# A change to a kernel

A Trainium2 kernel in raw Bass. Each change is traced through the code before it is run; then its result is given, and at the end why.

## The inputs

From the reference program:

~~~python
kernel_name = 'mk_decoder_preln_d1_seqx_r4_b4bb73'
~~~

The reference program's inputs, by name, type and shape:

~~~text
x: float32 [4, 512, 256]
ctx_1024: float32 [4, 512, 256]
L0_attn_w_qkv: float32 [768, 256]
L0_attn_w_proj: float32 [256, 256]
L0_attn_b_proj: float32 [256]
L0_attn_rel_bias_table: float32 [32, 16]
L0_xattn_igate_kernel: float32 [768, 4]
L0_xattn_igate_bias: float32 [4]
L0_xattn_fgate_kernel: float32 [768, 4]
L0_xattn_fgate_bias: float32 [4]
L0_xattn_rms_scale: float32 [64]
L0_ffn_Wq: float32 [256, 256]
L0_ffn_bq: float32 [256]
L0_ffn_Wk: float32 [256, 256]
L0_ffn_bk: float32 [256]
L0_ffn_Wv: float32 [256, 256]
L0_ffn_bv: float32 [256]
L0_ffn_Wo: float32 [256, 256]
L0_ffn_bo: float32 [256]
L0_ffn_Wg: float32 [256, 8]
L0_ffn_bg: float32 [8]
L0_ffn_W1: float32 [8, 256, 1024]
L0_ffn_b1: float32 [8, 1024]
L0_ffn_W2: float32 [8, 1024, 256]
L0_ffn_b2: float32 [8, 256]
~~~

## The kernel

This version passes the check below. Parts that the changes do not touch are left out, as marked.

~~~python
from contextlib import ExitStack
import numpy as np
import concourse.bass as bass
from concourse import mybir
ALU = mybir.AluOpType
ACT = mybir.ActivationFunctionType
AX = mybir.AxisListType
F32 = mybir.dt.float32
F32R = mybir.dt.float32r
P = 128
BATCH, SEQ, CH = 4, 512, 256
TOKENS = BATCH * SEQ
TT = SEQ // P
CT = CH // P
HEADS, HD = 16, 16
# ... lines 16 to 20 left out
XH, XD = 4, 64
TRI = sum(SEQ - P * j for j in range(TT))
EXPERTS, HID = 8, 1024
# ... lines 24 to 37 left out
        self.sem, self.per = sem, per
    def wait(self, eng, turn, count):
        eng.wait_ge(self.sem, turn * self.per + count)
def build_layer(nc, x, ctx_in, w_qkv_t, w_proj_t, b_proj, rel_table, onehot, tri_mask,
                g_q, g_k, g_v, gate_bias, rms_scale,
                wq, bq, wk, bk, wv, bv, wo, bo, wg, bg, w1, b1, w2, b2, out):
    def scratch(name, shape):
        return nc.dram_tensor(f"scratch_{name}", shape, F32, kind="Internal")
    x2_dram = scratch("x2", (BATCH, TT, P, CH)).ap()
    base_dram = scratch("base", (BATCH, TT, P, CH)).ap()
    gate_dram = scratch("gate", (EXPERTS, TOKENS)).ap()
    with ExitStack() as whole:
        ps = whole.enter_context(nc.psum_tensor("ps", [P, 8, 512], F32))
        ident = whole.enter_context(nc.sbuf_tensor("ident", [P, P], F32))
        attention_part(nc, ps, ident, x, w_qkv_t, w_proj_t, b_proj, rel_table, onehot,
                       scratch("bias", (HEADS, 2 * SEQ)), scratch("qk", (BATCH, 2, 2, CH, SEQ)).ap(), x2_dram)
        with ExitStack() as late:
            x_half = late.enter_context(nc.sbuf_tensor("x_half", [P, 2, CT, TOKENS], F32R))
            w_raw = late.enter_context(nc.sbuf_tensor("w_raw", [P, 2, CT * HID], F32))
# ... lines 57 to 63 stand in the diff
    with ExitStack() as ctx:
        def sb(name, shape, dt=F32):
            return ctx.enter_context(nc.sbuf_tensor(name, shape, dt))
        def signal(name, per=1):
            sems.append(nc.alloc_semaphore(name))
            return Signal(sems[-1], per)
# ... lines 70 to 83 left out
        rstd = sb("rstd", [P, 2, TT])
# ... lines 85 to 96 left out
        setup_pool = signal("setup_pool")
# ... lines 98 to 102 left out
        tick = signal("tick")
# ... lines 104 to 108 left out
        ln_rstd = signal("ln_rstd", 2)
# ... lines 110 to 145 left out
        def steps_of_entries(fori, at_step):
            for step in range(AHEAD):
                at_step(0, step, True, False)
            with fori(0, BATCH - 1) as b:
# ... lines 150 to 153 left out
            for step in range(AHEAD, END):
                at_step(BATCH - 1, step, False, True)
# ... lines 156 to 160 left out
        def _(sp):
# ... lines 162 to 170 left out
            def store_halves(b, m):
                lo_done.wait(sp, b, m + 1)
                sp.sem_inc(tick.sem, 1)
# ... lines 174 to 176 left out
            def load_stacks(b, g):
                qk_stored[g // 2].wait(sp, b, 64)
                sp.sem_inc(tick.sem, 1)
# ... lines 180 to 184 left out
            def store_x2(b):
                x2_done.wait(sp, b, TT)
                sp.sem_inc(tick.sem, 1)
                sp.dma_start(x2_dram[b].rearrange("t p c -> p t c"), x2[:]).then_inc(x2_stored.sem, 16)
            def entry(b, first, last):
                scored.wait(sp, b, GROUP * TT)
                sp.sem_inc(tick.sem, 1)
# ... lines 192 to 194 left out
                if not last:
                    x_biased.wait(sp, b, 1)
                    sp.sem_inc(tick.sem, 1)
                    sp.dma_start(x_in[:], x[b + 1].rearrange("(t p) c -> p t c", p=P)).then_inc(x_loaded.sem, 16)
                scored.wait(sp, b, GROUP * TT * 2)
                sp.sem_inc(tick.sem, 1)
                load_stacks(b, 3)
                if not last:
                    for g in (0, 1):
# ... lines 204 to 206 left out
                        sp.sem_inc(tick.sem, 1)
# ... lines 208 to 212 left out
            sp.sem_inc(x2_stored.sem, 16)
            entry(0, True, False)
            with sp.Fori(1, BATCH - 1) as b:
                entry(b, False, False)
            entry(BATCH - 1, False, True)
            store_x2(BATCH - 1)
            sp.wait_ge(x2_stored.sem, 16 * (BATCH + 1))
        @block.gpsimd
        def _(pool):
            pool.memset(ident[:], 0.0).then_inc(setup_pool.sem, 1)
            pool.memset(flip[:], 0.0).then_inc(setup_pool.sem, 1)
            pool.wait_ge(setup_pool.sem, 2)
            pool.affine_select(out=ident[:], in_=ident[:], compare_op=ALU.not_equal, fill=1.0, base=0,
                               pattern=[[-1, P]], channel_multiplier=1).then_inc(setup_pool.sem, 1)
            pool.affine_select(out=flip[:], in_=flip[:], compare_op=ALU.not_equal, fill=1.0, base=-(P - 1),
                               pattern=[[1, P]], channel_multiplier=1).then_inc(setup_pool.sem, 1)
            pool.memset(eps[:], LN_EPS).then_inc(setup_pool.sem, 1)
            pool.memset(values[:], 0.0).then_inc(setup_pool.sem, 1)
            pool.wait_ge(setup_pool.sem, 6)
            pool.memset(values[:, :, :, HD:HD + 1], 1.0).then_inc(setup_pool.sem, 1)
# ... lines 233 to 236 left out
            with pool.Fori(0, BATCH) as b:
                for u in range(UNITS):
                    if u == X_UNIT:
# ... lines 240 to 242 left out
                        pool.sem_inc(tick.sem, 1)
                        pool.tensor_tensor(x2[:], x_in[:], b_row[:].unsqueeze(1).to_broadcast([P, TT, CH]), ALU.add) \
                            .then_inc(x_biased.sem, 1)
                    maxed.wait(pool, b, u + 1)
                    pool.sem_inc(tick.sem, 1)
                    pool.tensor_scalar(biased[:, u % 4, :], biased[:, u % 4, :], -1.0, row_max[:, u % 4:u % 4 + 1],
                                       ALU.mult, ALU.add).then_inc(shifted.sem, 1)
        @block.scalar
        def _(act):
            def rstd_of(b):
                ln_mv.wait(act, b, TT)
                act.activation(rstd[:, 0, :], mv[:, :, 1], ACT.Ln, bias=eps[:, 0:1]).then_inc(ln_rstd.sem, 1)
                ln_rstd.wait(act, b, 1)
                act.activation(rstd[:, 1, :], rstd[:, 0, :], ACT.Exp, scale=-0.5).then_inc(ln_rstd.sem, 1)
            def copy_xT(b, c):
                xT_ps.wait(act, b, c + 1)
                act.activation(xnT[:, c, :], ps[:, FRONT_BANK, :], ACT.Copy).then_inc(xT_done.sem, 1)
            def high_half(b, m, bank=FRONT_BANK):
# ... lines 261 to 263 left out
                act.activation(qk_hi[:, m % 2, :].rearrange("p (t q) -> p t q", t=TT), half_source(m, bank), ACT.Copy,
                               scale=HD ** -0.5 if m % 2 == 0 else 1.0).then_inc(hi_done.sem, 1)
            def at_step(b, step, first, last):
                pair = (step - T_LAG - 1) // 2
                if step % 2 == (T_LAG + 1) % 2 and 0 <= pair < UNITS // 2:
# ... lines 269 to 273 left out
                    act.activation(
                        probs[:, h % (2 * GROUP), :, t * P:(t + 2) * P].rearrange("p k (a q) -> p a k q", a=2),
                        ps[:, bank:bank + 2, :].rearrange("p a (k q) -> p a k q", k=TT), ACT.Exp, scale=-1.0) \
                        .then_inc(exped.sem, 1)
                if step == ATT_T_STEP + 1:
                    attT_ps.wait(act, b, 1)
                    act.activation(attT[:, 0, :], ps[:, FRONT_BANK, :], ACT.Copy).then_inc(attT_done.sem, 1)
                if not last:
                    if step == LN_STEP + TT + 1:
                        rstd_of(b + 1)
# ... lines 284 to 290 left out
            act.wait_ge(setup_pool.sem, 7)
            rstd_of(0)
# ... lines 293 to 302 left out
        def _(pe):
            pe.wait_ge(setup_pool.sem, 7)
# ... lines 305 to 309 left out
            def turn_x(b, c, bank=FRONT_BANK):
# ... lines 311 to 313 left out
                for t in range(TT):
                    mm = pe.transpose(ps[:, bank, t * P:(t + 1) * P], xn[:, t, c * P:(c + 1) * P], ident[:])
# ... lines 316 to 336 left out
            def at_step(b, step, first, last):
# ... lines 338 to 371 left out
                if step in ot_step:
                    g = ot_step[step]
                    out_copied.wait(pe, b, g + 1)
                    for t in range(TT):
                        mm = pe.transpose(ps[:, OUT_BANK, t * P:(t + 1) * P], out_t[:, t * P:(t + 1) * P], ident[:])
# ... lines 377 to 379 left out
                if step == ATT_T_STEP:
# ... lines 381 to 383 left out
                    for c in range(CT):
                        for t in range(TT):
                            mm = pe.transpose(ps[:, (FRONT_BANK, OUT_BANK)[c], t * P:(t + 1) * P],
                                              att[:, t, c * P:(c + 1) * P], ident[:])
# ... lines 388 to 409 left out
        def _(dve):
            def statistics(b, t):
# ... lines 412 to 415 left out
                if t >= 1:
                    ln_stats.wait(dve, b, t)
                    dve.sem_inc(tick.sem, 1)
                    dve.bn_aggr(mv[:, t - 1, :], stats[:, t - 1, :]).then_inc(ln_mv.sem, 1)
            def normalise(b, t):
                ln_rstd.wait(dve, b, 2)
                dve.tensor_scalar(xn[:, t, :], x_in[:, t, :], mv[:, t, 0:1], rstd[:, 1, t:t + 1],
# ... lines 423 to 436 left out
            def at_step(b, step, first, last):
                if step < UNITS:
# ... lines 439 to 444 left out
                    dve.sem_inc(tick.sem, 1)
                    at = (TT - 1 - t) * P
                    dve.tensor_tensor_reduce(out=biased[:, step % 4, :], in0=ps[:, SCORE_BANKS[step % 2], :],
                                             in1=strip[:, h, at:at + SEQ], scale=1.0, scalar=LOWEST,
                                             op0=ALU.add, op1=ALU.max, accum_out=row_max[:, step % 4:step % 4 + 1]) \
# ... lines 450 to 454 left out
                if step - FOLLOW in ot_step:
# ... lines 456 to 460 left out
                    dve.tensor_tensor(
                        att[:, :, g * GROUP * HD:(g + 1) * GROUP * HD].rearrange("p t (h d) -> p t h d", h=GROUP),
                        turned_out[:, :, :, 0:HD],
                        r_sum[:].unsqueeze(3).to_broadcast([P, TT, GROUP, HD]), ALU.mult).then_inc(att_done.sem, 1)
# ... lines 465 to 469 left out
                if step in (PROJ_STEP + 1, PROJ_STEP + 2):
# ... lines 471 to 473 left out
                    dve.tensor_tensor(x2[:, 2 * i:2 * i + 2, :],
                                      ps[:, (FRONT_BANK, OUT_BANK)[i], :].rearrange("p (t c) -> p t c", t=2),
                                      x2[:, 2 * i:2 * i + 2, :], ALU.add).then_inc(x2_done.sem, 2)
# ... lines 477 to 497 left out
class MixingEntry:
    def __init__(self, sb, signal, i):
        def sig(name, per=1):
            return signal(f"{name}{i}", per)
        self.i = i
        self.bank = [4 * i + k for k in range(4)]
# ... lines 504 to 514 left out
        self.rstd = sb(f"m_rstd{i}", [P, 2, TT])
# ... lines 516 to 522 left out
        self.lines = view(4 * SEQ).rearrange("p (a n) -> p a n", a=4)
        self.r_bc = view(XH * SEQ).rearrange("p (h n) -> p h n", h=XH)
        self.r_diag = view(XH * SEQ).rearrange("p (h j n) -> p h j n", h=XH, j=TT)
        self.decay = view(XH * TRI).rearrange("p (h n) -> p h n", h=XH)
        r_flat = self.r_bc.rearrange("p h n -> p (h n)")
# ... lines 528 to 544 left out
        self.ln_rstd = sig("m_ln_rstd", 2 * 2)
        self.ln_out = sig("m_ln_out", 2 * TT)
        self.ctxT_ps = sig("ctxT_ps", CT)
        self.ctxT_done = sig("ctxT_done", CT)
        self.xT_ps = sig("m_xT_ps", 2 * CT)
        self.xT_done = sig("m_xT_done", 2 * CT)
        self.gates_ps = sig("gates_ps", 1)
        self.gate_steps = sig("gate_steps", 3)
# ... lines 553 to 563 stand in the diff
        self.lin_oT_ps = sig("lin_oT_ps", XH)
        self.lin_oT_done = sig("lin_oT_done", XH)
        self.lin_out_ps = sig("lin_out_ps", XH)
        self.lin_out_done = sig("lin_out_done", XH)
        self.lin_steps = sig("lin_steps", 5)
        self.lin_sq_done = sig("lin_sq_done", 1)
# ... lines 570 to 590 left out
        self.xf_hi_done = sig("xf_hi_done", CT)
        self.xf_lo_done = sig("xf_lo_done", CT)
        self.logit_ps = sig("logit_ps", 1)
        self.soft_steps = sig("soft_steps", 6)
        self.soft_exp = sig("soft_exp", 1)
        self.gateT_ps = sig("gateT_ps", 1)
# ... lines 597 to 603 stand in the diff
    tri_at = [sum(SEQ - P * i for i in range(j)) for j in range(TT)]
    with ExitStack() as ctx:
        def sb(name, shape, dt=F32):
            return ctx.enter_context(nc.sbuf_tensor(name, shape, dt))
        def signal(name, per=1):
            return Signal(sems.enter_context(nc.semaphore(name)), per)
        w_ffn = sb("w_ffn", [P, 4, CT, CH])
        w_gate = sb("w_gate", [P, CT, EXPERTS])
        gate_raw = sb("gate_raw", [P, 3, CT, 2 * XH])
        gate_w = sb("gate_w", [P, 2, CT, F_ROW + XH])
        gate_col = sb("gate_col", [F_ROW + XH, 1])
        b_qk = sb("b_qk", [P, 2, CT])
# ... lines 616 to 621 stand in the diff
        gate_cols = ((0, slice(0, XH)), (XH, slice(F_ROW, F_ROW + XH)))
        halves = [MixingEntry(sb, signal, i) for i in range(2)]
        setup_loads = signal("m_setup_loads")
        setup_pool = signal("m_setup_pool")
        gate_loads = signal("gate_loads")
        gate_w_done = signal("gate_w_done")
        rms_done = signal("rms_done")
        tick = signal("m_tick")
        block = ctx.enter_context(nc.Block())
        @block.sync
        def _(sp):
            def load_x(s, pair):
                sp.dma_start(s.x_in[:], x2_dram[pair * 2 + s.i].rearrange("t p c -> p t c")).then_inc(s.x_loaded.sem, 16)
# ... lines 635 to 639 left out
                    sp.dma_start(s.lin_v[:, t, :, 0:XD],
                                 ctx_in[pair * 2 + s.i, t * P:(t + 1) * P, :].rearrange("p (h d) -> p h d", h=XH)) \
                        .then_inc(s.v_loaded.sem, 16)
            def turn(pair, last):
                for s in halves:
                    if not last:
# ... lines 646 to 660 stand in the diff
                        sp.sem_inc(tick.sem, 1)
                        load_values(s, pair + 1)
                    for s in halves:
                        s.x3_steps.wait(sp, pair, 3)
                        sp.sem_inc(tick.sem, 1)
                        load_x(s, pair + 1)
                for s in halves:
                    s.base_done.wait(sp, pair, 2)
                    sp.sem_inc(tick.sem, 1)
                    sp.dma_start(base_dram[pair * 2 + s.i].rearrange("t p c -> p t c"), s.base).then_inc(s.stored.sem, 16)
                for s in halves:
                    s.gateT_done.wait(sp, pair, 2)
                    sp.sem_inc(tick.sem, 1)
                    sp.dma_start(gate_dram.rearrange("e (b n) -> e b n", b=BATCH)[:, pair * 2 + s.i, :],
                                 s.gate_t[0:EXPERTS, :]).then_inc(s.stored.sem, 16)
            for s in halves:
                load_x(s, 0)
            for s in halves:
# ... lines 679 to 681 left out
            loads = [
                (tri[:], tri_mask), (bg_row, bg), (rms_row, rms_scale),
                (b_qk[:, 0, :], bq), (b_qk[:, 1, :], bk), (rows[:, 0, :], bv), (rows[:, 1, :], bo),
                (w_gate[:], wg.rearrange("(c p) n -> p c n", p=P))]
            loads += [(gate_col[at, :], gate_bias[col:col + XH, :]) for col, at in gate_cols]
            loads += [(w_ffn[:, i], w.rearrange("(c p) n -> p c n", p=P)) for i, w in enumerate((wq, wk, wv, wo))]
# ... lines 688 to 690 left out
            for s in halves:
                sp.sem_inc(s.stored.sem, 32)
                load_values(s, 0)
            sp.dma_start(w_raw[:, 0, :].rearrange("p (c n) -> p c n", c=CT),
                         w1[0].rearrange("(c p) n -> p c n", p=P)).then_inc(raw_loaded.sem, 16)
            sp.dma_start(w_raw[:, 1, :].rearrange("p (k n) -> p k n", k=HT),
                         w2[0].rearrange("(k p) n -> p k n", p=P)).then_inc(raw_loaded.sem, 16)
            with sp.Fori(0, PAIRS - 1) as pair:
                turn(pair, False)
            turn(PAIRS - 1, True)
            for s in halves:
                sp.wait_ge(s.stored.sem, 32 * (PAIRS + 1))
        @block.gpsimd
        def _(pool):
            pool.memset(eps[:, 0:1], LN_EPS).then_inc(setup_pool.sem, 1)
# ... lines 706 to 714 stand in the diff
                pool.tensor_tensor(gate_w[:, 1, :, at], gate_raw[:, 1, :, col:col + XH],
                                   gate_raw[:, 2, :, col:col + XH], ALU.add).then_inc(gate_w_done.sem, 1)
            pool.wait_ge(setup_loads.sem, 16 * SETUP_LOADS)
            pool.tensor_scalar(rms_row, rms_row, 1.0, None, ALU.add).then_inc(rms_done.sem, 1)
            with pool.Fori(0, PAIRS) as pair:
                for s in halves:
                    s.ln_out.wait(pool, pair, 2 * TT)
                    pool.tensor_tensor(s.xf0_bo, s.xn[:], rows[:, 1:2, :].to_broadcast([P, TT, CH]), ALU.add) \
                        .then_inc(s.xf0_biased.sem, 1)
                for s in halves:
                    s.xf_done.wait(pool, pair, TT)
# ... lines 726 to 742 stand in the diff
                    act.activation(s.ctxT[:, c, :], ps[:, s.bank[c], :], ACT.Copy).then_inc(s.ctxT_done.sem, 1)
# ... lines 744 to 762 stand in the diff
                    last = act.activation(s.decay[:, h, at:at + P], s.r_diag[:, h, j, :], ACT.Exp, bias=bias, scale=-1.0)
                    if j < TT - 1:
                        last = act.activation(s.decay[:, h, at + P:at + SEQ - P * j], s.r_bc[:, h, P * (j + 1):SEQ],
                                              ACT.Exp, bias=bias, scale=-1.0)
                    last.then_inc(s.decay_done.sem, 1)
            def square(s, pair):
                s.lin_steps.wait(act, pair, 4)
                act.activation(s.lin_sq, s.lin_h, ACT.Square).then_inc(s.lin_sq_done.sem, 1)
            def rms_factor(s, pair):
                s.lin_steps.wait(act, pair, 5)
                act.activation(s.tiny[:, 12, :], s.tiny[:, 11, :], ACT.Ln, bias=eps[:, 1:2], scale=1.0 / XD) \
                    .then_inc(s.lin_rs.sem, 1)
                s.lin_rs.wait(act, pair, 1)
                act.activation(s.tiny[:, 13, :], s.tiny[:, 12, :], ACT.Exp, scale=-0.5).then_inc(s.lin_rs.sem, 1)
# ... lines 777 to 781 left out
            def exps(s, pair):
                for t in range(TT):
                    s.maxed.wait(act, pair, 2 * t + 2)
                    act.activation(s.p[:, t, :], ps[:, s.bank[t], :], ACT.Exp, bias=s.tiny[:, 14, 4 + t:5 + t],
                                   scale=CH ** -0.5, accum_out=s.tiny[:, 14, 8 + t:9 + t]).then_inc(s.exped.sem, 1)
            def probs_copies(s, pair):
                for t in range(0, TT, 2):
                    s.pT_ps.wait(act, pair, t + 1)
                    act.activation(s.pT[:, :, t * P:(t + 1) * P], ps[:, s.bank[t], :].rearrange("p (k q) -> p k q", k=TT),
                                   ACT.Copy).then_inc(s.pT_done.sem, 1)
            def a_copy(s, pair):
                s.a_ps.wait(act, pair, 1)
                act.activation(s.aT[:, 0, :], ps[:, s.bank[0], :], ACT.Copy).then_inc(s.a_done.sem, 1)
            def xf_copies(s, pair):
                for c in range(CT):
                    s.xfT_ps.wait(act, pair, c + 1)
                    act.activation(s.xnT[:, c, :], ps[:, s.bank[c], :], ACT.Copy).then_inc(s.xfT_done.sem, 1)
            def gate_exps(s, pair):
                s.soft_steps.wait(act, pair, 3)
# ... lines 801 to 819 stand in the diff
                decays(b, pair, 2)
                square(a, pair)
                decays(b, pair, 3)
# ... lines 823 to 836 stand in the diff
                q_copies(b, pair)
                a_copy(a, pair)
                exps(b, pair)
                probs_copies(b, pair)
                xf_copies(a, pair)
# ... lines 842 to 846 left out
        def _(pe):
            def turn_rows(src, banks, done):
                for c in range(CT):
                    for t in range(TT):
                        mm = pe.transpose(ps[:, banks[c], t * P:(t + 1) * P], src[:, t, c * P:(c + 1) * P], ident[:])
# ... lines 852 to 868 left out
            def turn_output(s, pair, h):
# ... lines 870 to 872 left out
                for t in range(TT):
                    mm = pe.transpose(ps[:, s.bank[3], t * (XD + 1):(t + 1) * (XD + 1)],
                                      s.lin_oT[0:XD + 1, t * P:(t + 1) * P], ident[0:XD + 1, 0:XD + 1])
                mm.then_inc(s.lin_out_ps.sem, 1)
            def gates(s, pair):
# ... lines 878 to 888 stand in the diff
                for i, line in enumerate((1, 3)):
                    for t in range(TT):
                        mm = pe.transpose(ps[:, s.bank[3], 64 * i + t * XH:64 * i + (t + 1) * XH],
                                          s.lines[0:XH, line, t * P:(t + 1) * P], ident[0:XH, 0:XH])
                mm.then_inc(s.cols_ps.sem, 1)
            def mlstm(s, pair):
                s.cols_done.wait(pe, pair, 1)
                s.v_loaded.wait(pe, pair, 16 * TT)
                for h in range(XH + 1):
                    for j in range(TT):
                        if h < XH and h + j > 0:
                            lin_scores(s, pair, TT * h + j)
                        if h >= 1:
# ... lines 902 to 907 stand in the diff
                turn_rows(s.xn, s.bank[0:2], s.xT_ps)
            def qk_products(s, pair):
                s.xT_done.wait(pe, pair, 2 * CT)
                for i in range(2):
                    for c in range(CT):
# ... lines 913 to 935 left out
            def turn_probs(s, pair):
                for t in range(TT):
                    s.exped.wait(pe, pair, t + 1)
                    for k in range(TT):
                        mm = pe.transpose(ps[:, s.bank[t], k * P:(k + 1) * P], s.p[:, t, k * P:(k + 1) * P], ident[:])
# ... lines 941 to 967 left out
            def turn_gates(s, pair):
                s.soft_steps.wait(pe, pair, 6)
                exps = s.tiny[:, 2:4, :].rearrange("p a b -> p (a b)").rearrange("p (t e) -> p t e", t=TT)
                for t in range(TT):
                    mm = pe.transpose(ps[0:EXPERTS, s.bank[3], t * P:(t + 1) * P], exps[:, t, :], ident[:])
                mm.then_inc(s.gateT_ps.sem, 1)
            a, b = halves
            with pe.Fori(0, PAIRS) as pair:
                for s in halves:
                    s.ctx_loaded.wait(pe, pair, 16)
                    turn_rows(s.ctx_rows, s.bank[0:2], s.ctxT_ps)
                for s in halves:
                    s.ln_out.wait(pe, pair, TT)
                    s.gateT_done.wait(pe, pair, 1)
                    turn_rows(s.xn, s.bank[2:4], s.xT_ps)
                for s in halves:
# ... lines 984 to 993 stand in the diff
                v_products(a, pair)
                scores(a, pair)
                turn_probs(a, pair)
                turn_x(b, pair)
                qk_products(b, pair)
# ... lines 999 to 1012 left out
        def _(dve):
            def row_statistics(s, pair, phase, src):
                for t in range(TT):
                    dve.bn_stats(s.stats[:, t, :], src[:, t, :]).then_inc(s.ln_stats.sem, 1)
                for t in range(TT):
                    s.ln_stats.wait(dve, pair, TT * phase + t + 1)
                    dve.sem_inc(tick.sem, 1)
                    dve.bn_aggr(s.mv[:, t, :], s.stats[:, t, :]).then_inc(s.ln_mv.sem, 1)
            def normalise(s, pair, phase, src):
                s.ln_rstd.wait(dve, pair, 2 * phase + 2)
                for t in range(TT):
                    dve.tensor_scalar(s.xn[:, t, :], src[:, t, :], s.mv[:, t, 0:1], s.rstd[:, 1, t:t + 1],
# ... lines 1025 to 1029 left out
            def x_copy(s, pair, phase):
                s.xT_ps.wait(dve, pair, CT * phase + 2)
                dve.tensor_copy(s.xnT[:, 1, :], ps[:, s.bank[3 - 2 * phase], :]).then_inc(s.xT_done.sem, 1)
            def gate_inputs(s, pair):
                s.gates_ps.wait(dve, pair, 1)
                s.stored.wait(dve, pair, 32)
                dve.tensor_scalar(s.lines[0:XH, 1, :], ps[F_ROW:F_ROW + XH, s.bank[1], :],
                                  gate_col[F_ROW:F_ROW + XH, 0:1], None, ALU.add).then_inc(s.gate_steps.sem, 1)
                s.gate_steps.wait(dve, pair, 1)
                dve.scalar_tensor_tensor(out=s.lines[0:XH, 2, :], in0=s.lines[0:XH, 1, :], scalar=-1.0,
                                         in1=s.lines[0:XH, 1, :], op0=ALU.mult, op1=ALU.max) \
                    .then_inc(s.gate_steps.sem, 1)
            def gate_lines(s, pair):
                s.gate_acts.wait(dve, pair, 2)
                dve.scalar_tensor_tensor(out=s.lines[0:XH, 3, :], in0=s.lines[0:XH, 1, :], scalar=0.0,
                                         in1=s.lines[0:XH, 2, :], op0=ALU.min, op1=ALU.subtract) \
                    .then_inc(s.gate_steps.sem, 1)
                s.gate_steps.wait(dve, pair, 3)
                dve.tensor_tensor_scan(s.lines[0:XH, 0, :], s.lines[0:XH, 3, :], zeros[0:XH, :], 0.0,
                                       ALU.add, ALU.add).then_inc(s.line_steps.sem, 1)
                s.line_steps.wait(dve, pair, 1)
                dve.scalar_tensor_tensor(out=s.lines[0:XH, 1, :], in0=ps[0:XH, s.bank[1], :], scalar=gate_col[0:XH, 0:1],
                                         in1=s.lines[0:XH, 0, :], op0=ALU.add, op1=ALU.subtract) \
                    .then_inc(s.line_steps.sem, 1)
                s.line_steps.wait(dve, pair, 2)
                dve.tensor_tensor_scan(s.lines[0:XH, 2, :], s.lines[0:XH, 1, :], s.lines[0:XH, 1, :], LOWEST,
                                       ALU.max, ALU.max).then_inc(s.line_steps.sem, 1)
                s.line_steps.wait(dve, pair, 3)
                dve.tensor_tensor(s.lines[0:XH, 3, :], s.lines[0:XH, 0, :], s.lines[0:XH, 2, :], ALU.add) \
                    .then_inc(s.line_steps.sem, 1)
            def columns(s, pair):
                s.cols_ps.wait(dve, pair, 1)
# ... lines 1062 to 1072 stand in the diff
                s.decay_done.wait(dve, pair, n + 1)
                part = s.decay[:, h, tri_at[j]:tri_at[j] + width]
                dve.scalar_tensor_tensor(out=part, in0=ps[:, s.bank[n % 2], 0:width], scalar=XD ** -0.5,
                                         in1=part, op0=ALU.mult, op1=ALU.mult).then_inc(s.lin_weights.sem, 1)
            def divide(s, pair):
                s.lin_out_done.wait(dve, pair, XH)
# ... lines 1079 to 1082 left out
                dve.tensor_scalar(s.tiny[:, 15, :], s.tiny[:, 10, :], GATE_EPS, None, ALU.add) \
# ... lines 1084 to 1087 left out
                dve.tensor_tensor(s.lin_h, s.lin_out[:, :, :, 0:XD],
                                  s.tiny[:, 7, :].rearrange("p (t h) -> p t h", t=TT).unsqueeze(3)
                                  .to_broadcast([P, TT, XH, XD]), ALU.mult).then_inc(s.lin_steps.sem, 1)
            def sum_squares(s, pair):
                s.lin_sq_done.wait(dve, pair, 1)
                dve.tensor_reduce(s.tiny[:, 11, :], s.lin_sq.rearrange("p t h d -> p (t h) d"), AX.X, ALU.add) \
                    .then_inc(s.lin_steps.sem, 1)
            def scale_heads(s, pair):
                s.lin_rs.wait(dve, pair, 2)
                heads_of = s.lin_h.rearrange("p t h d -> p (t h) d")
                dve.tensor_tensor(heads_of, heads_of, s.tiny[:, 13, :].unsqueeze(2).to_broadcast([P, TT * XH, XD]),
                                  ALU.mult).then_inc(s.x3_steps.sem, 1)
                s.x3_steps.wait(dve, pair, 1)
                dve.tensor_tensor(heads_of, heads_of, rms_row.unsqueeze(1).to_broadcast([P, TT * XH, XD]), ALU.mult) \
                    .then_inc(s.x3_steps.sem, 1)
            def add_heads(s, pair):
                s.x3_steps.wait(dve, pair, 2)
                dve.tensor_tensor(s.x3[:], s.x_in[:], s.lin_h.rearrange("p t h d -> p t (h d)"), ALU.add) \
# ... lines 1106 to 1108 left out
            def k_copies(s, pair):
                for c in range(CT):
                    s.qk_ps.wait(dve, pair, CT + c + 1)
                    dve.tensor_scalar(s.k[:, c, :], ps[:, s.bank[c], :], b_qk[:, 1, c:c + 1], None, ALU.add) \
                        .then_inc(s.k_done.sem, 1)
            def v_copies(s, pair):
                for i in range(TT // 2):
                    s.v_ps.wait(dve, pair, i + 1)
                    dve.tensor_tensor(s.v[:, 2 * i:2 * i + 2, :], ps[:, s.bank[2 + i], :].rearrange("p (t c) -> p t c", t=2),
                                      rows[:, 0:1, :].to_broadcast([P, 2, CH]), ALU.add).then_inc(s.v_done.sem, 1)
# ... lines 1119 to 1135 left out
            def xf_rows(s, pair):
                s.xf0_biased.wait(dve, pair, 1)
                s.sum_done.wait(dve, pair, 1)
                for t in range(TT):
                    s.wo_ps.wait(dve, pair, t + 1)
                    dve.scalar_tensor_tensor(out=s.xn[:, t, :],
                                             in0=ps[:, s.bank[2 + t // 2], (t % 2) * CH:(t % 2 + 1) * CH],
                                             scalar=s.tiny[:, 14, 12 + t:13 + t], in1=s.xf0_bo[:, t, :],
                                             op0=ALU.mult, op1=ALU.add).then_inc(s.xf_done.sem, 1)
# ... lines 1145 to 1152 left out
            def gate_logits(s, pair):
                logits = s.tiny[:, 0:2, :].rearrange("p a b -> p (a b)").rearrange("p (t e) -> p t e", t=TT)
                s.logit_ps.wait(dve, pair, 1)
                dve.tensor_tensor(logits, ps[:, s.bank[2], 0:TT * EXPERTS].rearrange("p (t e) -> p t e", t=TT),
                                  bg_row.unsqueeze(1).to_broadcast([P, TT, EXPERTS]), ALU.add) \
# ... lines 1158 to 1161 left out
                dve.tensor_tensor(logits, logits, s.tiny[:, 4, 0:TT].unsqueeze(2).to_broadcast([P, TT, EXPERTS]),
                                  ALU.subtract).then_inc(s.soft_steps.sem, 1)
            def gate_softmax(s, pair):
                exps = s.tiny[:, 2:4, :].rearrange("p a b -> p (a b)").rearrange("p (t e) -> p t e", t=TT)
                s.soft_exp.wait(dve, pair, 1)
                dve.tensor_reduce(s.tiny[:, 5, 0:TT], exps, AX.X, ALU.add).then_inc(s.soft_steps.sem, 1)
# ... lines 1168 to 1170 left out
                dve.tensor_tensor(exps, exps, s.tiny[:, 6, 0:TT].unsqueeze(2).to_broadcast([P, TT, EXPERTS]),
# ... lines 1172 to 1175 left out
            for s in halves:
                dve.sem_inc(s.gateT_done.sem, 1)
                dve.sem_inc(s.base_done.sem, 1)
            a, b = halves
            for_a = {(0, 3): divide, (1, 1): sum_squares, (2, 1): scale_heads, (2, 3): add_heads}
            with dve.Fori(0, PAIRS) as pair:
                for s in halves:
                    s.x_loaded.wait(dve, pair, 16)
                    row_statistics(s, pair, 0, s.x_in)
                for s in halves:
                    s.base_done.wait(dve, pair, 1)
                    normalise(s, pair, 0, s.x_in)
# ... lines 1188 to 1207 stand in the diff
                        normalise(a, pair, 1, a.x3)
                    for h in range(XH - 2, XH):
                        copy_out(s, pair, h)
                x_copy(a, pair, 1)
                divide(b, pair)
                sum_squares(b, pair)
# ... lines 1214 to 1237 left out
def expert_part(nc, ps, ident, x_half, w_raw, raw_loaded, w1, b1, w2, b2, base_dram, gate_dram, out):
# ... lines 1239 to 1246 left out
    with ExitStack() as ctx:
        def sb(name, shape, dt=F32):
            return ctx.enter_context(nc.sbuf_tensor(name, shape, dt))
# ... lines 1250 to 1264 left out
        tick = signal("e_tick")
# ... lines 1266 to 1280 left out
        def _(sp):
            def load_weights(e):
                sp.dma_start(w_raw[:, 0, :].rearrange("p (c n) -> p c n", c=CT),
                             w1[e].rearrange("(c p) n -> p c n", p=P)).then_inc(raw_loaded.sem, 16)
                sp.dma_start(w_raw[:, 1, :].rearrange("p (k n) -> p k n", k=HT),
                             w2[e].rearrange("(k p) n -> p k n", p=P)).then_inc(raw_loaded.sem, 16)
            sp.dma_start(bias1[:], b1).then_inc(bias_loads.sem, 16)
            sp.dma_start(bias2[:], b2).then_inc(bias_loads.sem, 16)
            sp.dma_start(gate_bc[:, 0, :], gate_dram[0].partition_broadcast(P)).then_inc(gate_loaded[0].sem, 16)
            sp.wait_ge(w_lo_done.sem, 2)
            load_weights(1)
            with sp.Fori(0, EXPERTS // 2 - 1) as pair:
                e = pair * 2
                for half in range(2):
                    y_added.wait(sp, e + half, 1)
                    sp.sem_inc(tick.sem, 1)
                    sp.dma_start(gate_bc[:, 1 - half, :], gate_dram[e + half + 1].partition_broadcast(P)) \
                        .then_inc(gate_loaded[1 - half].sem, 16)
                    w_lo_done.wait(sp, e + half + 1, 2)
                    sp.sem_inc(tick.sem, 1)
                    load_weights(e + half + 2)
            sp.wait_ge(y_added.sem, (EXPERTS - 2) * NT * CT + 1)
            sp.dma_start(gate_bc[:, 1, :], gate_dram[EXPERTS - 1].partition_broadcast(P)) \
                .then_inc(gate_loaded[1].sem, 16)
            sp.dma_start(base[:], base_dram.rearrange("b t p c -> p (b t) c")).then_inc(base_loaded.sem, 16)
# ... lines 1306 to 1310 left out
        def _(pe):
# ... lines 1312 to 1352 left out
            for t in range(TOKENS // P):
                if t >= 8:
                    pe.wait_ge(out_ready.sem, t - 7)
                for c in range(CT):
                    mm = pe.transpose(ps[:, t % 8, c * P:(c + 1) * P], yT[:, c, t * P:(t + 1) * P], ident[:])
                mm.then_inc(y_turned.sem, 1)
        @block.gpsimd
        def _(pool):
            pool.sem_inc(y_used.sem, HR)
            pool.memset(yT[:], 0.0).then_inc(y_zero.sem, 1)
        @block.scalar
        def _(act):
            def split_high(e, slot, i):
                raw_loaded.wait(act, e, 32)
                act.activation(w_half[:, slot, 0, i, :], w_raw[:, i, :], ACT.Copy).then_inc(w_hi_done.sem, 1)
            def expert(e, half, last):
                for n in range(STEPS):
# ... lines 1370 to 1372 left out
                    act.sem_inc(tick.sem, 1)
                    act.activation(hidden[:, n % 2, :], ps[:, n % ZR, :], ACT.Relu, bias=bias).then_inc(hid_done.sem, 1)
                    y_used.wait(act, e, n + 1)
                    act.sem_inc(tick.sem, 1)
# ... lines 1377 to 1379 left out
            act.sem_inc(hi_done.sem, ZR)
# ... lines 1381 to 1389 left out
        def _(dve):
# ... lines 1391 to 1394 left out
            def add_output(e, half, t):
                y_used.wait(dve, e, HT * (t + 1) + HR)
                for c in range(CT):
                    dve.scalar_tensor_tensor(out=gated[:, c, :], in0=ps[:, ZR + (t % 2) * CT + c, :],
                                             scalar=bias2[:, c, bass.ds(e, 1)],
                                             in1=gate_bc[:, half, t * SEQ:(t + 1) * SEQ],
                                             op0=ALU.add, op1=ALU.mult).then_inc(gated_done.sem, 1)
                for c in range(CT):
                    gated_done.wait(dve, e, CREDIT + t * CT + c + 1)
                    dve.tensor_tensor(yT[:, c, t * SEQ:(t + 1) * SEQ], yT[:, c, t * SEQ:(t + 1) * SEQ],
                                      gated[:, c, :], ALU.add).then_inc(y_added.sem, 1)
# ... lines 1406 to 1419 left out
            dve.sem_inc(gated_done.sem, CREDIT)
            dve.sem_inc(lo_done.sem, 2)
# ... lines 1422 to 1433 left out
            for t in range(TOKENS // P):
                dve.wait_ge(y_turned.sem, t + 1)
                dve.tensor_tensor(base[:, t, :], ps[:, t % 8, 0:CH], base[:, t, :], ALU.add).then_inc(out_ready.sem, 1)
# ... lines 1437 to 1445 left out
def kernel(**inputs):
# ... lines 1447 to 1451 left out
    def columns(v):
        return v.reshape(-1, P).T
    gates = np.concatenate([a["xattn_igate_kernel"], a["xattn_fgate_kernel"]], axis=1)
    hidden = np.arange(P)
    arrays = {
# ... lines 1457 to 1463 left out
        "wq": a["ffn_Wq"], "bq": columns(a["ffn_bq"]), "wk": a["ffn_Wk"], "bk": columns(a["ffn_bk"]),
        "wv": a["ffn_Wv"], "bv": on_all(a["ffn_bv"]), "wo": a["ffn_Wo"], "bo": on_all(a["ffn_bo"]),
        "wg": a["ffn_Wg"], "bg": on_all(a["ffn_bg"]),
        "w1": a["ffn_W1"], "b1": a["ffn_b1"].reshape(EXPERTS, HT, P).transpose(2, 1, 0),
        "w2": a["ffn_W2"], "b2": a["ffn_b2"].reshape(EXPERTS, CT, P).transpose(2, 1, 0),
# ... lines 1469 to 1478 left out
    return result.results[0]["out"].reshape(BATCH, SEQ, CH)
~~~

## The check

Each version is built for the chip and then run in the instruction-level simulator with its race detector on. The run must end, and the outputs must be finite and agree with the reference within bounds. A version can fail by a data race, a semaphore race, a deadlock, NaN or inf, wrong values, a read of memory that it has not written, or a refusal by the build. The simulator fills memory that was never written with NaN and refuses most reads of bytes that still belong to an earlier tile.

## Change 1, to the kernel above

~~~diff
--- before.py
+++ after.py
@@ -57,7 +57,7 @@
             raw_loaded = Signal(whole.enter_context(nc.semaphore("raw_loaded")), 32)
             mixing_part(nc, whole, ps, ident, x_half, w_raw, raw_loaded, ctx_in, tri_mask, g_q, g_k, g_v,
                         gate_bias, rms_scale, wq, bq, wk, bk, wv, bv, wo, bo, wg, bg, w1, w2,
-                        x2_dram, scratch("r", (BATCH, XH, SEQ)).ap(), base_dram, gate_dram)
+                        x2_dram, base_dram, gate_dram)
             expert_part(nc, ps, ident, x_half, w_raw, raw_loaded, w1, b1, w2, b2, base_dram, gate_dram, out)
 def attention_part(nc, ps, ident, x, w_qkv_t, w_proj_t, b_proj, rel_table, onehot, bias_dram, qk_dram, x2_dram):
     sems = []
@@ -553,11 +553,11 @@
         self.gate_acts = sig("gate_acts", 2)
         self.line_steps = sig("line_steps", 4)
         self.expm_done = sig("expm_done", 1)
-        self.r_stored = sig("r_stored", 16)
-        self.r_loaded = sig("r_loaded", 16)
+        self.r_ps = sig("r_ps", XH)
+        self.r_copied = sig("r_copied", XH)
         self.cols_ps = sig("cols_ps", 1)
         self.cols_done = sig("cols_done", 1)
-        self.diag_done = sig("diag_done", 1)
+        self.diag_done = sig("diag_done", XH)
         self.decay_done = sig("decay_done", XH * TT)
         self.lin_ps = sig("lin_ps", XH * TT)
         self.lin_weights = sig("lin_weights", XH * TT)
@@ -597,7 +597,7 @@
         self.gateT_done = sig("gateT_done", 1)
         self.stored = sig("m_stored", 16 * 2)
 def mixing_part(nc, sems, ps, ident, x_half, w_raw, raw_loaded, ctx_in, tri_mask, g_q, g_k, g_v, gate_bias, rms_scale,
-                wq, bq, wk, bk, wv, bv, wo, bo, wg, bg, w1, w2, x2_dram, r_dram, base_dram, gate_dram):
+                wq, bq, wk, bk, wv, bv, wo, bo, wg, bg, w1, w2, x2_dram, base_dram, gate_dram):
     PAIRS = BATCH // 2
     SETUP_LOADS = 14
     F_ROW = 32
@@ -616,6 +616,7 @@
         rows = sb("rows", [P, 2, CH])
         small = sb("small", [P, EXPERTS + XD])
         tri = sb("tri", [P, P])
+        row_of = sb("row_of", [XH, XH, P])
         zeros = sb("zeros", [P, SEQ])
         eps = sb("m_eps", [P, 2])
         bg_row, rms_row = small[:, 0:EXPERTS], small[:, EXPERTS:EXPERTS + XD]
@@ -646,15 +647,6 @@
                         s.ctxT_ps.wait(sp, pair, CT)
                         sp.sem_inc(tick.sem, 1)
                         load_ctx(s, pair + 1)
-                for s in halves:
-                    s.line_steps.wait(sp, pair, 3)
-                    sp.sem_inc(tick.sem, 1)
-                    sp.dma_start(r_dram[pair * 2 + s.i], s.lines[0:XH, 2, :]).then_inc(s.r_stored.sem, 16)
-                for s in halves:
-                    s.r_stored.wait(sp, pair, 16)
-                    sp.sem_inc(tick.sem, 1)
-                    sp.dma_start(s.r_bc, r_dram[pair * 2 + s.i].rearrange("h n -> (h n)").partition_broadcast(P)
-                                 .rearrange("p (h n) -> p h n", h=XH)).then_inc(s.r_loaded.sem, 16)
                 if not last:
                     for s in halves:
                         s.lin_oT_ps.wait(sp, pair, XH)
@@ -706,9 +698,11 @@
             pool.memset(eps[:, 1:2], RMS_EPS).then_inc(setup_pool.sem, 1)
             pool.memset(zeros[:], 0.0).then_inc(setup_pool.sem, 1)
             pool.memset(gate_w[:], 0.0).then_inc(setup_pool.sem, 1)
+            pool.tensor_copy(row_of[:], ident[0:XH, 0:XH].unsqueeze(2).to_broadcast([XH, XH, P])) \
+                .then_inc(setup_pool.sem, 1)
             for s in halves:
                 pool.memset(s.lin_v[:, :, :, XD:XD + 1], 1.0).then_inc(setup_pool.sem, 1)
-            pool.wait_ge(setup_pool.sem, 6)
+            pool.wait_ge(setup_pool.sem, 7)
             pool.wait_ge(gate_loads.sem, 16 * 3)
             for col, at in gate_cols:
                 pool.tensor_copy(gate_w[:, 0, :, at], gate_raw[:, 0, :, col:col + XH]).then_inc(gate_w_done.sem, 1)
@@ -726,17 +720,21 @@
                     pool.tensor_tensor(s.base, s.x3[:], s.xn[:], ALU.add).then_inc(s.base_done.sem, 1)
         @block.scalar
         def _(act):
-            def rstd_of(s, pair, phase):
+            def rstd_of(entries, pair, phase):
+                for s in entries:
+                    ln_var(s, pair, phase)
+                for s in entries:
+                    s.ln_rstd.wait(act, pair, 2 * phase + 1)
+                    act.activation(s.rstd[:, 1, :], s.rstd[:, 0, :], ACT.Exp, scale=-0.5).then_inc(s.ln_rstd.sem, 1)
+            def ln_var(s, pair, phase):
                 s.ln_mv.wait(act, pair, TT * (phase + 1))
                 act.activation(s.rstd[:, 0, :], s.mv[:, :, 1], ACT.Ln, bias=eps[:, 0:1]).then_inc(s.ln_rstd.sem, 1)
-                s.ln_rstd.wait(act, pair, 2 * phase + 1)
-                act.activation(s.rstd[:, 1, :], s.rstd[:, 0, :], ACT.Exp, scale=-0.5).then_inc(s.ln_rstd.sem, 1)
             def copy_oT(s, pair, h):
                 s.lin_oT_ps.wait(act, pair, h + 1)
                 if h >= 1:
                     s.lin_out_ps.wait(act, pair, h)
                 act.activation(s.lin_oT[0:XD + 1, :], ps[0:XD + 1, s.bank[2], :], ACT.Copy).then_inc(s.lin_oT_done.sem, 1)
-            act.wait_ge(setup_pool.sem, 6)
+            act.wait_ge(setup_pool.sem, 7)
             def context_copies(s, pair):
                 for c in range(CT):
                     s.ctxT_ps.wait(act, pair, c + 1)
@@ -744,19 +742,24 @@
             def x_copy(s, pair, phase):
                 s.xT_ps.wait(act, pair, CT * phase + 1)
                 act.activation(s.xnT[:, 0, :], ps[:, s.bank[2 - 2 * phase], :], ACT.Copy).then_inc(s.xT_done.sem, 1)
-            def gate_functions(s, pair):
+            def gate_exp(s, pair):
                 s.gate_steps.wait(act, pair, 2)
                 act.activation(s.lines[0:XH, 2, :], s.lines[0:XH, 2, :], ACT.Exp, scale=-1.0).then_inc(s.gate_acts.sem, 1)
+            def gate_ln(s, pair):
                 s.gate_acts.wait(act, pair, 1)
                 act.activation(s.lines[0:XH, 2, :], s.lines[0:XH, 2, :], ACT.Ln, bias=1.0).then_inc(s.gate_acts.sem, 1)
             def exp_stabiliser(s, pair):
                 s.line_steps.wait(act, pair, 4)
                 act.activation(s.lines[0:XH, 3, :], s.lines[0:XH, 3, :], ACT.Exp, scale=-1.0).then_inc(s.expm_done.sem, 1)
+            def r_copies(s, pair):
+                for h in range(XH):
+                    s.r_ps.wait(act, pair, h + 1)
+                    act.activation(s.r_bc[:, h, P:SEQ], ps[:, s.bank[1 + h % 2], P:SEQ], ACT.Copy).then_inc(s.r_copied.sem, 1)
             def decays(s, pair, h):
                 if h == 0:
                     s.cols_done.wait(act, pair, 1)
-                    s.r_loaded.wait(act, pair, 16)
-                    s.diag_done.wait(act, pair, 1)
+                s.diag_done.wait(act, pair, h + 1)
+                s.r_copied.wait(act, pair, h + 1)
                 for j in range(TT):
                     bias = s.tiny[:, 8, j * XH + h:j * XH + h + 1]
                     at = tri_at[j]
@@ -801,19 +804,25 @@
                 act.activation(s.tiny[:, 2:4, :], s.tiny[:, 0:2, :], ACT.Exp).then_inc(s.soft_exp.sem, 1)
             a, b = halves
             with act.Fori(0, PAIRS) as pair:
+                rstd_of(halves, pair, 0)
                 for s in halves:
                     context_copies(s, pair)
-                    rstd_of(s, pair, 0)
                 for s in halves:
                     x_copy(s, pair, 0)
                 for s in halves:
-                    gate_functions(s, pair)
-                for s in halves:
-                    exp_stabiliser(s, pair)
-                for h in range(XH):
-                    decays(a, pair, h)
-                    if h >= 2:
-                        copy_oT(a, pair, h - 2)
+                    gate_exp(s, pair)
+                for s in halves:
+                    gate_ln(s, pair)
+                r_copies(a, pair)
+                exp_stabiliser(a, pair)
+                decays(a, pair, 0)
+                decays(a, pair, 1)
+                exp_stabiliser(b, pair)
+                decays(a, pair, 2)
+                r_copies(b, pair)
+                copy_oT(a, pair, 0)
+                decays(a, pair, 3)
+                copy_oT(a, pair, 1)
                 for h in range(2):
                     decays(b, pair, h)
                     copy_oT(a, pair, h + 2)
@@ -823,14 +832,14 @@
                 copy_oT(b, pair, 0)
                 rms_factor(a, pair)
                 copy_oT(b, pair, 1)
-                rstd_of(a, pair, 1)
+                rstd_of((a,), pair, 1)
                 copy_oT(b, pair, 2)
                 copy_oT(b, pair, 3)
                 x_copy(a, pair, 1)
                 square(b, pair)
                 q_copies(a, pair)
                 rms_factor(b, pair)
-                rstd_of(b, pair, 1)
+                rstd_of((b,), pair, 1)
                 exps(a, pair)
                 probs_copies(a, pair)
                 x_copy(b, pair, 1)
@@ -878,11 +887,22 @@
                 s.ctxT_done.wait(pe, pair, CT)
                 s.xT_done.wait(pe, pair, CT)
                 pe.wait_ge(gate_w_done.sem, 4)
+                pe.wait_ge(setup_pool.sem, 7)
                 for i, rhs in enumerate((s.xnT, s.ctxT)):
                     for c in range(CT):
                         mm = pe.matmul(ps[0:F_ROW + XH, s.bank[1], :], gate_w[:, i, c, :], rhs[:, c, :],
                                        start=(i == 0 and c == 0), stop=(i == 1 and c == CT - 1))
                 mm.then_inc(s.gates_ps.sem, 1)
+            def spread_r(s, pair):
+                s.line_steps.wait(pe, pair, 3)
+                pe.sem_inc(tick.sem, 1)
+                for h in range(XH):
+                    if h >= 2:
+                        s.r_copied.wait(pe, pair, h - 1)
+                        s.diag_done.wait(pe, pair, h - 1)
+                        pe.sem_inc(tick.sem, 1)
+                    pe.matmul(ps[:, s.bank[1 + h % 2], :], row_of[:, h, :], s.lines[0:XH, 2, :],
+                              start=True, stop=True).then_inc(s.r_ps.sem, 1)
             def columns(s, pair):
                 s.expm_done.wait(pe, pair, 1)
                 pe.sem_inc(tick.sem, 1)
@@ -902,6 +922,9 @@
                             lin_values(s, pair, h - 1, j)
                         if h >= 2 and j == 1:
                             turn_output(s, pair, h - 2)
+                    if s is a and h == 1:
+                        spread_r(b, pair)
+                        columns(b, pair)
                 turn_output(s, pair, XH - 1)
             def turn_x(s, pair):
                 s.ln_out.wait(pe, pair, 2 * TT)
@@ -984,10 +1007,10 @@
                     gates(s, pair)
                 for s in halves:
                     lin_scores(s, pair, 0)
-                for s in halves:
-                    columns(s, pair)
-                for s in halves:
-                    mlstm(s, pair)
+                spread_r(a, pair)
+                columns(a, pair)
+                mlstm(a, pair)
+                mlstm(b, pair)
                 pe.wait_ge(setup_loads.sem, 16 * SETUP_LOADS)
                 turn_x(a, pair)
                 qk_products(a, pair)
@@ -1062,11 +1085,11 @@
                 dve.tensor_copy(s.tiny[:, 8:10, :],
                                 ps[:, s.bank[3], 0:128].rearrange("p (i a) -> p i a", i=2)[:, :, 0:16]) \
                     .then_inc(s.cols_done.sem, 1)
-                s.r_loaded.wait(dve, pair, 16)
-                dve.tensor_tensor(s.r_diag.rearrange("p a b n -> p (a b) n"),
-                                  s.r_bc.rearrange("p h (j n) -> p (h j) n", n=P),
-                                  tri[:].unsqueeze(1).to_broadcast([P, XH * TT, P]), ALU.add) \
-                    .then_inc(s.diag_done.sem, 1)
+            def r_diagonals(s, pair):
+                for h in range(XH):
+                    s.r_ps.wait(dve, pair, h + 1)
+                    dve.tensor_tensor(s.r_diag[:, h], ps[:, s.bank[1 + h % 2], :].rearrange("p (j n) -> p j n", j=TT),
+                                      tri[:].unsqueeze(1).to_broadcast([P, TT, P]), ALU.add).then_inc(s.diag_done.sem, 1)
             def weights(s, pair, h, j):
                 n, width = TT * h + j, SEQ - P * j
                 s.lin_ps.wait(dve, pair, n + 1)
@@ -1188,20 +1211,24 @@
                 for s in halves:
                     x_copy(s, pair, 0)
                 dve.wait_ge(setup_loads.sem, 16 * SETUP_LOADS)
-                dve.wait_ge(setup_pool.sem, 6)
+                dve.wait_ge(setup_pool.sem, 7)
                 dve.wait_ge(rms_done.sem, 1)
                 for s in halves:
                     gate_inputs(s, pair)
-                for s in halves:
-                    gate_lines(s, pair)
-                for s in halves:
-                    columns(s, pair)
+                gate_lines(a, pair)
+                r_diagonals(a, pair)
+                columns(a, pair)
                 for s in halves:
                     for h in range(XH):
                         for j in range(TT):
                             weights(s, pair, h, j)
                             if s is b and (h, j) in for_a:
                                 for_a[h, j](a, pair)
+                        if s is a and h == 0:
+                            gate_lines(b, pair)
+                        if s is a and h == 1:
+                            r_diagonals(b, pair)
+                            columns(b, pair)
                         if h >= 2:
                             copy_out(s, pair, h - 2)
                     if s is b:
~~~

### Trace

1. The hunks, in order.
- The `r` DRAM scratch and the `r_dram` argument go.
- `r_stored`/`r_loaded` become `r_ps`/`r_copied` (per XH=4), and `diag_done` becomes per 4.
- `row_of` [4,4,128] F32 is added, 2 KiB per partition.
- SP loses the r store and the r broadcast load.
- Pool builds `row_of`, and the setup count goes from 6 to 7.
- ScalarE: `rstd_of` takes a tuple and moves first; `gate_functions` splits; `r_copies` is new; `decays` waits per head; the order changes.
- PE: `gates` waits for setup; `spread_r` writes `bank[1 + h % 2]`; b's spread and columns sit inside `mlstm(a)` after h=1.
- VectorE: `r_diagonals` reads PSUM per head; the order changes.

2. Setup counts. Pool increments for `eps` twice, `zeros`, `gate_w`, `row_of` and two `lin_v` memsets: 2+1+1+1+2 = 7. The printed waits on Pool, ScalarE, PE and VectorE all say 7. `ident` was filled in the attention block, before this one. PE reads `row_of` only after `pe.wait_ge(setup_pool.sem, 7)` in `gates`. Every byte of `row_of` is written.

3. Values. `row_of[k,h,m] = ident[k,h]`, so the matmul gives `lines[h,2,n]` on all 128 output partitions. K=4 and both operands start at partition 0. The output is 512 fp32 columns, one bank. `start=True` on each single matmul overwrites. The scan output in line 2 is finite, so zero times it stays zero. VectorE takes one PSUM input plus `tri` from SBUF, which is legal; ScalarE reads PSUM and writes SBUF.

4. Is any part of `r_bc` read unwritten? `r_copies` writes columns 128 to 511. `decays` reads `P * (j + 1):SEQ`: 128.., 256.., 384.., and nothing at j=3. The diagonal blocks come from `r_diag`, all four of which are written. Columns 0 to 127 are not read as `r_bc` in printed lines. The aliases built from `r_flat` are left out.

5. Banks of a (0 to 3). The gates output in bank 1 is last read for `line_steps` 2, and `spread_r` waits for 3. Bank 2 held xT; PE waited `xT_done` CT in `gates`. Head 2 reuses bank 1 after `r_copied` 1 and `diag_done` 1; head 3 reuses bank 2 after 2 and 2. Second pair: the thresholds become 5 and 6, with increments at 4+1 and 4+2.

6. Can `lin_scores` n=1 overwrite head 2 in bank 1 too early? `mlstm` waits `cols_done`. On VectorE `columns(a)` follows `r_diagonals(a)`. Its `cols_ps` comes from PE after `expm_done`, and on ScalarE `exp_stabiliser(a)` follows `r_copies(a)`. Both queues are strict FIFO by the Trainium skill's PSUM page, so both sets of reads precede. The same chain protects bank 2 before `lin_values`. For b, banks 5 and 6 are closed by `cols_done` of b.

7. Does the interleave deadlock? PE reaches `spread_r(b)` after heads 0 and 1 of a. VectorE then has `gate_lines(b)` behind weights n=0..3, and `gate_acts(b)` 2 was reached early. ScalarE runs decays a0, a1, `exp_stabiliser(b)`, decays a2, `r_copies(b)`; decays a2 needs only a's finished signals. So b's `r_ps` 1 and 2 release ScalarE and VectorE, whose counts release heads 2 and 3. `expm_done(b)` is already given, so PE `columns(b)` runs. `copy_oT(a,0)` needs `lin_oT_ps` 1 from PE head 1, before the spread. No cycle appears in the printed lines; the waits inside `lin_scores` and `lin_values` are left out.

8. `rstd_of(halves)` first: it waits for VectorE statistics, which wait only for `x_loaded` and their own counts. Phase 0 uses `ln_rstd` 1 and 2, and phase 1 waits for 3. A rewrite of `rstd` follows the new `ln_mv`, issued after the old normalise reads. No trouble.

9. Removed SP blocks: their waits were `line_steps` 3 and `r_stored`. The remaining loads keep their own guards: `lin_oT_ps` 4 for values, `x3_steps` 3 for x, `base_done` 2 and `gateT_done` 2 for stores. None leaned on the r broadcast for an order visible here. Each new semaphore has one incrementing engine, so no wait can be met by a different one.

10. Is anything between the two readers of the spread bank? ScalarE: `s.r_ps.wait(act, pair, h + 1)`, then it reads `ps[:, s.bank[1 + h % 2], P:SEQ]`. VectorE: `s.r_ps.wait(dve, pair, h + 1)`, then it reads `ps[:, s.bank[1 + h % 2], :]`. For a, h=0, both start on `r_ps` 1 and read bank 1 over all four quadrants. `r_copies` does not wait for `diag_done`, and `r_diagonals` does not wait for `r_copied`. PE waits for both, but only before its rewrite. The same happens for h=1 in bank 2, and for b in banks 5 and 6.

11. Are two reads harmless? The bytes do not change, so an ordinary read/write race does not exist. Yet the Trainium skill's PSUM page states that ScalarE-read with VectorE-read on one bank and quadrant raises a collision and mostly returns wrong data. In the older code r came from SBUF, where this rule does not apply. Other printed pairs split by bank: `x_copy` takes bank 2 on ScalarE and bank 3 on VectorE. The conflict is unordered in every pair; whether the race detector counts reads against reads is not shown.

12. Weighing. Counts, values, reuse of banks and the interleave hold on the printed lines. The one fault is the unordered double read of each spread bank, met first at h=0 of half a in the first pair. The forecast is a PSUM bank conflict, with real doubt because no bytes are altered and a detector that looks only for writes would let it through.

Verdict before the run: it fails with a data race (chance of passing: 47 in 100).

### Result

The version failed with a data race.

~~~text
PsumBankConflict: PSUM bank conflict (core 0): Activation READ(ps) and the earlier DVE READ(ps) both use PSUM bank 1, partitions 0-31, and nothing orders them: the earlier instruction is DVE instruction #682 and engine Activation is only synchronized with DVE instructions through #680.
Prior Instruction I-4489 : DVE TensorTensor wait:S[r_ps0]>=R[DVE_tmp_4478] out=[dt.float32@shared0_set+4096:[[11264, 128], [1, 512]]] in=[dt.float32@ps_set+512:[[4096, 128], [1, 512]], dt.float32@tri_set:[[128, 128], [0, 4], [1, 128]]] op=AluOpType.add  update:S[diag_done0]++1
Current Instruction I-3631 : ACT Activation wait:S[r_ps0]>=R[Activation_tmp_3594] out=[dt.float32@shared0_set+2176:[[11264, 128], [1, 384]]] in=[dt.float32@ps_set+640:[[4096, 128], [1, 384]], 0, 1, 0] func=ActivationFunctionType.Copy  update:S[r_copied0]++1
~~~

## Trying a fix

Steps 10 and 11 found this: ACT I-3631, waiting only on `r_ps0`, meets DVE I-4489 (#682) in bank 1; ACT knows DVE only through #680. This repair must order each pair of readers. Placing it in `r_copies` covers both halves and all heads.

~~~diff
--- before.py
+++ after.py
@@ -755,4 +755,5 @@
                 for h in range(XH):
                     s.r_ps.wait(act, pair, h + 1)
+                    s.diag_done.wait(act, pair, h + 1)
                     act.activation(s.r_bc[:, h, P:SEQ], ps[:, s.bank[1 + h % 2], P:SEQ], ACT.Copy).then_inc(s.r_copied.sem, 1)
             def decays(s, pair, h):
~~~

Each ScalarE copy now follows VectorE's completed read of that bank, and PE still waits for both before rewriting it. `diag_done` keeps 4 increments, all from VectorE. For b, VectorE needs a's decays of heads 0 and 1, which ScalarE issues before `r_copies(b)`, so no cycle forms on printed lines. The left-out aliases of `r_bc` and a fault hidden behind the first remain the risk, though a modest one. Chance of passing: 87 in 100.

The patched version passed the check.

The run confirms that ordering each copy after the add removes the conflict; the patched version was not run on a chip. The patch cures the fault and gives up the overlap of the two reads. The forecast's "PE still waits for both before rewriting it" holds in `spread_r` from head 2 on. Before `mlstm(b)` rewrites banks 5 and 6, the printed `cols_done` covers VectorE's reads but not ScalarE's of heads 2 and 3.

## Why change 1 failed

By the PSUM page of the Trainium skill, two engines may not be in one bank and quadrant at once, reads included. Before the change both readers took r from SBUF, filled by a DMA that they awaited.

A chip would be harmed too where the reads overlap in time: that page measures the collision on every execute with overlapping streams, mostly with wrong data. This kernel was not run on a chip.

The trace in hindsight. Step 10 decided it, by setting the two `r_ps` waits beside each other, and step 11 gave the right rule for two reads. One reason in step 6 is false: for half b, `cols_done` does not close banks 5 and 6 against ScalarE's reads. ScalarE runs `exp_stabiliser(b)` before `r_copies(b)`, so `expm_done` of b can be given before the copies, and `spread_r(b)` waits only for `r_copied` 1 and 2. What the printed order offers instead is that `decays(a, pair, 3)` comes after `r_copies(b, pair)` on ScalarE, while PE finishes `mlstm(a)` before `mlstm(b)`. The PE waits that would join the two likely stand in left-out lines. This was not the fault reported.

The result settles the doubt in steps 11 and 12: the detector does count read against read. The pass of the patched version supports the conclusions of steps 2 to 9 in the simulator, though not that reason in step 6. Step 4's aliases on `r_flat` and step 7's waits inside `lin_scores` and `lin_values` rested on left-out lines. The trace named no second fault, and the run of the patched version showed none.

To carry over. When a value moves from SBUF to PSUM and both ScalarE and VectorE read one bank and quadrant, even at different columns, check that a wait or a chain of waits orders the two reads; waiting for the matmul alone leaves them unordered. Reads in different banks or quadrants need no such order.
